# A change to a kernel

A Trainium2 kernel in raw Bass. Each change is traced through the code before it is run; then its result is given, and at the end why.

## The inputs

From the reference program:

~~~python
kernel_name = 'mk_gnn_resnorm_d2_gnn_r8_3ee653'
~~~

The reference program's inputs, by name, type and shape:

~~~text
x: float32 [6250, 64]
src: int32 [200000]
dst: int32 [200000]
edge_type_32: int32 [200000]
edge_weight: float32 [200000]
L0_gnn_weight: float32 [4, 64, 64]
L0_gnn_w_comp: float32 [32, 4]
L0_gnn_bias: float32 [64]
L1_gnn_W: float32 [64, 64]
L1_gnn_b: float32 [64]
~~~

## The kernel

This version passes the check below. Parts that the changes do not touch are left out, as marked.

~~~python
import concourse.bass as bass
from concourse import mybir
from contextlib import ExitStack
N = 6250
E = 200000
D = 64
R = 32
B = 4
P = 128
CH = 8
U = 3
WIN = 44
CHUNKS = -(-E // P)
ITERS = CHUNKS // (CH * U)
TAIL = CHUNKS - ITERS * CH * U
GROUPS = ITERS * U + 1
BLOCKS = -(-CHUNKS // P)
LEFT = CHUNKS - (BLOCKS - 1) * P
TURN = 4
TURNS = -(-BLOCKS // TURN)
STEPS = (ITERS + 1) * U
TILES = -(-N // P)
WB = 107
NPAD = TILES * P + max(WIN, WB)
BATCH_TILES = (7, 7, 7, 7, 7, 6, 4, 4)
BATCHES = len(BATCH_TILES)
BATCH = max(BATCH_TILES)
FIRST_TILE = [sum(BATCH_TILES[:b]) for b in range(BATCHES + 1)]
HALF = B // 2
EXTRA = -(-N // WIN)
DENSE = U * CH
QUAD = 4
QUADS = CH // QUAD
QUARTERS = U * QUADS
DENSE_CHUNKS = ITERS * DENSE
SPREAD = 7
LANE = P // QUAD
LEAST = 91
BLK = TILES * WB
KEYS = TILES * SPREAD
REACH = SPREAD - 1
OWN = SPREAD - 2
OVER = 4
DENSE_OF = [range(s * CH, s * CH + CH) for s in range(U)]
PAIRS = DENSE // 2
NODES_OF = [OWN] * (DENSE - 1) + [SPREAD]
LAST_BANK = (DENSE - 1) % 4
ROUND = 12582912.0
TURNED_AT = (11, 20, 29, 39, 48, 56, 61)
FIRST_APPLIED = TURNED_AT[0]
FIRST_REGULAR = 5
FIRST_STEPS = FIRST_REGULAR * U
TWO_HOTS = (5, 8, 12)
FIRST_KEYS_AT = (2, 4, 10)
LATER_KEYS_AT = (12, 21, 30, 40, 49)
KEY_PIECES = [(0, 1), (1, 4), (5, 10)] + [(15 + 10 * m, 10) for m in range(5)]
MOST_KEYS = 10
CHECKED_AT = TURNED_AT[-1]
OPEN = (8, 18, 27, 36, 46, 54, 59)
QUOTA = {1: (1, 1, 1), 2: (1, 1, 1), 3: (2, 1, 2), 4: (3, 2, 2), 5: (3, 3, 3), 6: (3, 3, 3)}
AHEAD_FROM = 5
SLOT = BATCH * P
EARLY_SLOTS = (TILES - BATCH_TILES[-1]) * P // SLOT
FREED_BY = [min(b for b in range(BATCHES) if FIRST_TILE[b + 1] * P >= (v + 1) * SLOT) for v in range(EARLY_SLOTS)]
BANKS = 4
FETCHES = 4
MIXED_UNTIL = FIRST_REGULAR
FETCH_UNTIL = TURNED_AT[1] + 2
FETCHED = [i for i in range(FETCHES, FETCH_UNTIL) if i % FETCHES == FETCHES - 1]
FETCHED_ROWS = (24, 40, 32, 32)
# ... lines 71 to 76 stand in the diff
def tiles_done(b):
    return FIRST_TILE[batches_done(b)]
def first_hots():
    found, unit = {}, 0
    for step in range(2, FIRST_STEPS):
        found[step] = list(range(unit, unit + (2 if step in TWO_HOTS else 1)))
        unit = found[step][-1] + 1
    assert unit == FIRST_STEPS + 1
    return found
def apart(blocks):
    return [blocks[n] for m in range(0, len(blocks), 4) for n in (m + 1, m + 3, m, m + 2) if n < len(blocks)]
LATE = (4, 6, 14, 16, 18, 28)
NORMS_OF_Y = ((0, 1), (2, 3), (4, 5), (6,), (7,))
def plan_visits():
    steps, waiting = {}, []
    for i in range(ITERS):
        last = max([e for e in QUOTA if TURNED_AT[e] + 2 <= i], default=0)
        if last and i == TURNED_AT[last] + 2:
            seen = 0 if last == 1 else OPEN[last - 1]
            of_entered = [(b, k, k + 1, k == batches_done(b) > 0) for b in apart(range(seen, OPEN[last])) for k in range(batches_done(b), last + 1)]
            of_seen = [(b, last, last + 1, False) for b in apart(range(seen))]
            waiting = of_entered + waiting + of_seen if last >= AHEAD_FROM else waiting + of_seen + of_entered
        for s in range(U):
            n = QUOTA[last][s] if last else 0
            steps[i * U + s], waiting = waiting[:n], waiting[n:]
    late, joined = waiting[:LATE[-1]], [b for b, _, _, _ in waiting[LATE[-1]:]]
    assert all(unit[1:] == (BATCHES - 2, BATCHES - 1, False) for unit in waiting)
    rest = []
    for b in apart(range(TURNED_AT[-1])) + apart(range(TURNED_AT[-1], ITERS)):
        first = batches_done(b) if b >= OPEN[-1] else BATCHES - 1
        if b in joined:
            rest.append((b, BATCHES - 2, BATCHES, False))
        else:
            rest += [(b, k, k + 1, b >= OPEN[-1] and k == first) for k in range(first, BATCHES)]
    return steps, late, rest
VISITS, LEFT_OVER, REST = plan_visits()
UNITS = [unit for step in range(ITERS * U) for unit in VISITS[step]] + LEFT_OVER + REST
BEGUN = [sum(len(VISITS[m]) for m in range(n)) for n in range(ITERS * U + 1)]
REST_AT = len(UNITS) - len(REST)
LATE_AT = BEGUN[-1]
UNIT_WORDS = [(FIRST_TILE[end] - FIRST_TILE[k] + bool(with_partial)) * WB for _, k, end, with_partial in UNITS]
LATE_SLOT = max(UNIT_WORDS[LATE_AT:])
SLOTS = 27
COMPLETES = [max(n for n, (b, _, _, _) in enumerate(REST) if b < at) for at in TURNED_AT]
OVER_AT = 26
TAIL_AT = 40
KEPT_AT = {0: (40, 48), 10: (48, 56), 20: (56, 65)}
TRANSFORM_AFTER = [max(n + 1, OVER_AT + 5 * b + 2) for b, n in enumerate(COMPLETES)]
TAKE_AFTER = [n + 1 for n in TRANSFORM_AFTER]
BEGIN_AFTER = [min(n + 1, len(REST) - 1) for n in TAKE_AFTER]
NORM_AFTER = [min(n + 2, len(REST) - 1) for n in TAKE_AFTER]
EPS = 1e-5
TINY = 1.1754943508222875e-38
assert TAKE_AFTER[-1] <= NORM_AFTER[-1] < len(REST)
assert sum(FETCHED_ROWS) == P and len(FETCHED) <= 32 and FETCHED[-1] < ITERS - 1
assert 0 < TAIL <= CH and FIRST_TILE[-1] == TILES and GROUPS <= 2 * P
assert len(TURNED_AT) == BATCHES - 1 and sum(n for _, n in KEY_PIECES) == ITERS
assert (B * SPREAD) <= LANE and TAIL <= QUAD and N - 1 + WB <= NPAD
LAST = N - (TILES - 1) * P
def gnn_two_layers(nc, x, src, dst, etype, eweight, w0, w_comp, bias0, w1, bias1, out):
    f32 = mybir.dt.float32
    i32 = mybir.dt.int32
    bf16 = mybir.dt.bfloat16
    u8 = mybir.dt.uint8
    f16 = mybir.dt.float16
    ALU = mybir.AluOpType
    ACT = mybir.ActivationFunctionType
    AX = mybir.AxisListType
    table = nc.dram_tensor("x1_table", (TILES * P, D), f32, kind="Internal").ap()
    block_table = nc.dram_tensor("block_table", (ITERS * P, BLK), f32, kind="Internal").ap()
    partial_table = nc.dram_tensor("partial_table", (ITERS * P, WB), f32, kind="Internal").ap()
    edge_arrays = (src, dst, etype, eweight)
    SRC, DST, TYPE, WEIGHT = range(4)
    COLUMN = {SRC: 0, DST: 1, WEIGHT: 2}
    ctx = ExitStack()
    with ctx:
        def sb(name, shape, dt=f32):
            return ctx.enter_context(nc.sbuf_tensor(name, shape, dt))
        def pb(name, shape):
            return ctx.enter_context(nc.psum_tensor(name, shape, f32))
        def sem(name):
            return ctx.enter_context(nc.semaphore(name))
        ident = sb("ident", [P, P])
        ones = sb("ones", [P, P])
        lo = sb("lo", [P, 2])
        hi = sb("hi", [P, 2])
        span = sb("span", [P, 2])
        first_base = sb("first_base", [P, GROUPS])
        base_int = sb("base_int", [1, GROUPS], i32)
        max_span = sb("max_span", [P, 1])
        n_further = sb("n_further", [P, 1])
        no_node = sb("no_node", [P, P], bf16)
        over_of = sb("over_of", [P, 2])
        over_top = sb("over_top", [P, 8])
        over_ok = sb("over_ok", [P, OVER])
        over_chunk = sb("over_chunk", [1, OVER], i32)
        over_node = sb("over_node", [1, OVER], i32)
        over_idx = sb("over_idx", [P, OVER], i32)
        over_weights = sb("over_weights", [P, OVER])
        n_passes = sb("n_passes", [1, 1], i32)
        next_first = sb("next_first", [P, 2, 4], i32)
        worst = sb("worst", [P, 2])
        edges = sb("edges", [P, 3, CHUNKS])
        sources, dests, weights = (edges[:, COLUMN[a], :] for a in (SRC, DST, WEIGHT))
        idx = sb("idx", [P, U, CH], i32)
        gathered_rows = sb("gathered_rows", [P, U, CH, D + 4])
        y_room = gathered_rows[:, 1, :, :].rearrange("p c f -> p (c f)")[:, 0:BATCH * D].rearrange("p (t f) -> p t f", f=D)
        type_rows = sb("type_rows", [P, 2, QUARTERS, P], i32)
        type_hot = sb("type_hot", [P, U, 2, P], bf16)
        chunk_hits = sb("chunk_hits", [P, CH, SPREAD])
        chunk_factors = sb("chunk_factors", [P, 2, CH, LANE])
        window_row = sb("window_row", [P, B, WIN])
        window_keys = sb("window_keys", [P, QUADS, GROUPS])
        places = sb("places", [P, 2, QUADS, B, WIN])
        parts = sb("parts", [P, 2, QUADS, D])
        node_of_row = sb("node_of_row", [P, 1])
        basis_of_row = sb("basis_of_row", [P, 1])
        row_number = sb("row_number", [P, 1])
        tail_local = sb("tail_local", [P, TAIL])
        tail_starts = sb("tail_starts", [P, TAIL])
        offsets_room = sb("offsets_room", [65, ITERS * DENSE], i32)
        offsets = offsets_room[0:1, :].rearrange("p (i j) -> p i j", j=DENSE)
        listed_rows = offsets_room[32:32 + len(FETCHED), 0:P]
        fetched_rows = sb("fetched_rows", [P, D])
        LO_WORDS, NODE_WORDS, KEY_WORDS = 3 * PAIRS * P, PAIRS * KEYS, DENSE_CHUNKS // 2
        first_room = sb("first_room", [P, LO_WORDS + NODE_WORDS + 6 * KEY_WORDS])
        lo_room = first_room[:, 0:LO_WORDS]
        node_room = first_room[:, LO_WORDS:LO_WORDS + NODE_WORDS]
        key_words_at = [LO_WORDS + NODE_WORDS + q * KEY_WORDS for q in range(4)]
        hi_key, lo_key, node_key = (first_room[:, at:at + KEY_WORDS].bitcast(f16).rearrange("p (i j) -> p i j", j=DENSE)
                                    for at in key_words_at[0:3])
        starts = sb("starts", [P, ITERS, DENSE], mybir.dt.int16)
# ... lines 209 to 234 left out
        assert setup_at[0] <= LO_WORDS + NODE_WORDS
# ... lines 236 to 240 left out
        assert hits_at + CH * WIN <= LO_WORDS + NODE_WORDS and KEY_WORDS * 3 >= CHUNKS + GROUPS
# ... lines 242 to 274 left out
        assert (SLOTS - EARLY_SLOTS - n_room_slots) * LATE_SLOT <= LO_WORDS + NODE_WORDS + 6 * KEY_WORDS
# ... lines 276 to 280 left out
        for u, (b, k, end, with_partial) in enumerate(UNITS):
# ... lines 282 to 284 left out
                v = u % sum(freed_by <= opened for freed_by in FREED_BY)
            else:
                v = (EARLY_SLOTS + u - BEGUN[-1]) % SLOTS
            assert UNIT_WORDS[u] <= (SLOT if v < EARLY_SLOTS else LATE_SLOT)
            slot_of.append(v)
            used_last.append(free_at.get(v))
            free_at[v] = u
            loads_of[v] += 32 if with_partial else 16
            loads_until.append(loads_of[v])
        step_of_unit = [step for step in range(ITERS * U) for _ in VISITS[step]]
        loads_at, loads_begun = {step: [] for step in range(ITERS * U)}, 0
        for u in range(BEGUN[-1]):
            freed = (TURNED_AT[FREED_BY[slot_of[u]]] + 1) * U + 1 if used_last[u] is None else step_of_unit[used_last[u]]
            loads_begun = max(loads_begun, freed + 1, step_of_unit[u] - 2, UNITS[u][0] * U + 3 * U)
            assert loads_begun <= step_of_unit[u]
            loads_at[loads_begun].append(u)
        TOGETHER = BATCH * max(len(of) for of in NORMS_OF_Y)
        stats = sb("stats", [P, TOGETHER, 6])
        mean = sb("mean", [P, TOGETHER])
        half_diff = sb("half_diff", [P, TOGETHER])
        var_eps = sb("var_eps", [P, TOGETHER])
        std = sb("std", [P, TOGETHER])
        rstd = sb("rstd", [P, TOGETHER])
        neg_mean_rstd = sb("neg_mean_rstd", [P, TOGETHER])
        inv_deg = sb("inv_deg", [P, TILES])
        deg_scratch = sb("deg_scratch", [P, TILES])
        types_ps = pb("types_ps", [P, 512])
        coefs_ps = pb("coefs_ps", [P, 512])
        turn_ps = [types_ps, coefs_ps]
        partial_ps = coefs_ps[:, 64:64 + WB]
        dve_ps = pb("dve_ps", [P, 512])
        type_of_row = dve_ps[:, 0:1]
        win_iota = dve_ps[:, R:R + WIN]
        key_words = dve_ps[:, R + WIN:R + WIN + KEYS]
        key_iota = key_words.bitcast(f16).rearrange("p (v t) -> p v t", t=2)
        coef_w = dve_ps[:, 420:420 + CH * B].rearrange("p (c b) -> p c b", b=B)
        w_now_words = dve_ps[:, 460:460 + 3 * DENSE // 2].bitcast(i32)
        w_now = dve_ps[:, 460:460 + 3 * DENSE // 2].bitcast(bf16).rearrange("p (w j) -> p w j", w=3)
        key_now = dve_ps[:, 496:496 + QUADS]
        chunk_iota = dve_ps[:, R:R + SPREAD]
        sums_ps = [pb(f"sums_ps{s}", [P, 512]) for s in range(U)]
        node_ps = pb("node_ps", [P, 512])
        visit_ps = [coefs_ps[:, at:at + WB] for at in (176, 284, 392)]
        dense_ps = [pb("dense_ps", [P, 512]), node_ps, types_ps, sums_ps[2]]
        window_ps, parts_ps = sums_ps[0], sums_ps[1]
        over_ps = sums_ps[2]
        over_sums = coefs_ps[0:D, 0:OVER]
        tail_sums = partial_ps[0:D, 0:WIN]
        y_ps = [window_ps, parts_ps]
        x_loaded = sem("x_loaded")
        params_loaded = sem("params_loaded")
        dst_loaded = sem("dst_loaded")
        consts_ready = sem("consts_ready")
        pool_step = sem("pool_step")
        params_zeroed = sem("params_zeroed")
        diag_ready = sem("diag_ready")
        bases_spread = sem("bases_spread")
        passes_ready = sem("passes_ready")
        start_step = sem("start_step")
        bases_read = sem("bases_read")
        base_ready = sem("base_ready")
        base_again = sem("base_again")
        rows_loaded = {a: sem(f"rows_loaded{a}") for a in (SRC, DST, WEIGHT)}
        rows_are_float = {a: sem(f"rows_are_float{a}") for a in (SRC, DST)}
        types_loaded = [sem(f"types_loaded{r}") for r in range(2)]
        type_step = sem("type_step")
        wc_step = sem("wc_step")
        wc_ready = sem("wc_ready")
        sources_ready = sem("sources_ready")
        first_rows_loaded = sem("first_rows_loaded")
        weights_ready = sem("weights_ready")
        acc_zeroed = sem("acc_zeroed")
        rows_turned = sem("rows_turned")
        edges_ready = sem("edges_ready")
        idx_ready = sem("idx_ready")
        gathers_begun = sem("gathers_begun")
        counts_reset = sem("counts_reset")
        passes_begun = sem("passes_begun")
        rows_gathered = [sem(f"rows_gathered{s}") for s in range(U)]
        rows_listed = sem("rows_listed")
        bytes_listed = sem("bytes_listed")
        rows_fetched = [sem(f"rows_fetched{r}") for r in range(2)]
        types_hot = sem("types_hot")
        coefs_ready = sem("coefs_ready")
        hits_ready = sem("hits_ready")
        coefs_weighted = sem("coefs_weighted")
        factors_ready = sem("factors_ready")
        group_summed = sem("group_summed")
        window_added = sem("window_added")
        nodes_out = sem("nodes_out")
        nodes_read = sem("nodes_read")
        h_step = sem("h_step")
        y_preset = sem("y_preset")
        deg_step = sem("deg_step")
        stats_ready = sem("stats_ready")
        norm_step = sem("norm_step")
        var_ready = sem("var_ready")
        std_ready = sem("std_ready")
        norm_ready = sem("norm_ready")
        bias_ready = sem("bias_ready")
        x1_normed = sem("x1_normed")
        y_normed = sem("y_normed")
        normed = [x1_normed, y_normed]
        x1_step = sem("x1_step")
        early_step = sem("early_step")
        early_ready = sem("early_ready")
        x1_turned = sem("x1_turned")
        self_added = sem("self_added")
        upper_cleared = sem("upper_cleared")
        ones_row_set = sem("ones_row_set")
        x1_stored = sem("x1_stored")
        nexts_loaded = sem("nexts_loaded")
        test_step = sem("test_step")
        firsts_ready = sem("firsts_ready")
        row_counted = sem("row_counted")
        rows_known = sem("rows_known")
        keys_spread = sem("keys_spread")
        window_keys_ready = sem("window_keys_ready")
        chunks_local = sem("chunks_local")
        rows_read = sem("rows_read")
        part_copied = sem("part_copied")
        key_taken = sem("key_taken")
        place_ready = sem("place_ready")
        starts_spread = sem("starts_spread")
        windows_known = sem("windows_known")
        starts_copied = sem("starts_copied")
        starts_ready = sem("starts_ready")
        offsets_ready = sem("offsets_ready")
        room_zeroed = sem("room_zeroed")
        room_free = sem("room_free")
        key_step = sem("key_step")
        lo_hots_ready = sem("lo_hots_ready")
        hots_ready = sem("hots_ready")
        key_iota_ready = sem("key_iota_ready")
        weights_taken = sem("weights_taken")
        dense_summed = sem("dense_summed")
        chunk_copied = sem("chunk_copied")
        tail_zeroed = sem("tail_zeroed")
        blocks_stored = [sem(f"blocks_stored{r}") for r in range(2)]
        block_applied = sem("block_applied")
        partial_taken = sem("partial_taken")
        partials_stored = [sem(f"partials_stored{r}") for r in range(2)]
        tail_gathered = sem("tail_gathered")
        tail_weighed = sem("tail_weighed")
        unit_loaded = [sem(f"unit_loaded{v}") for v in range(len(slots))]
        unit_read = sem("unit_read")
        unit_added = sem("unit_added")
        tail_summed = sem("tail_summed")
        tail_added = sem("tail_added")
        over_step = sem("over_step")
        overs_known = sem("overs_known")
        overs_spread = sem("overs_spread")
# ... lines 437 to 445 left out
        WHOLE = 16 * CH
        PER_PASS = [ITERS * WHOLE + (16 * TAIL if s == 0 else 0) for s in range(U)]
        FREE = 2 * U + 1
        FREE_BANKS = 3
        FREE_HOTS = DENSE
# ... lines 451 to 453 left out
        ALL_HOTS = DENSE_CHUNKS + FREE_HOTS
# ... lines 455 to 485 left out
        def load_rows(queue, a):
            to = edge_rows[:, COLUMN[a], :, :] if a == WEIGHT else edge_rows[:, COLUMN[a], :, :].bitcast(i32)
            rows = edge_arrays[a].rearrange("(c e) -> c e", e=P)
            whole = (BLOCKS - 1) * P
            cuts = (0, TURN, BLOCKS - 1) if a == SRC else (0, BLOCKS - 1)
            for t0, t1 in zip(cuts, cuts[1:]):
                loaded = first_rows_loaded if (a, t0) == (SRC, 0) else rows_loaded[a]
                queue.dma_start(to[:, t0:t1, :], rows[t0 * P:t1 * P, :].rearrange("(t p) e -> p t e", p=P)).then_inc(loaded, 16)
            queue.wait_ge(room_zeroed, 1)
            for p0, p1 in even(LEFT):
                queue.dma_start(to[p0:p1, BLOCKS - 1, :], rows[whole + p0:whole + p1, :]).then_inc(rows_loaded[a], 16)
        def load_unit(queue, u):
            b, k, end, with_partial = UNITS[u]
            v = slot_of[u]
            if used_last[u] is not None:
# ... lines 501 to 507 left out
            else:
                queue.wait_ge(dense_summed, ALL_HOTS)
# ... lines 510 to 516 left out
        def _(sp):
# ... lines 518 to 541 left out
            for r in range(2):
                sp.sem_inc(blocks_stored[r], 16)
                sp.sem_inc(partials_stored[r], 16 * FIRST_PARTIAL[r])
            passes = load_passes(sp)
            early = load_early(sp)
            def list_rows():
                of_fetched = src[0:(FETCHED[-1] + 1) * DENSE * P].rearrange("(m e) -> m e", e=FETCHES * DENSE * P)[1:, (FETCHES * DENSE - 1) * P:]
                sp.dma_start(listed_rows, of_fetched).then_inc(rows_listed, 16)
            def fetch_rows(i):
                m, v = divmod(i, FETCHES)
                if m < 1 or m > len(FETCHED):
                    return
                n = m - 1
                if v == 0 and n:
                    sp.wait_ge(rows_read, FETCHED[n - 1] * U + U + FREE)
                first = sum(FETCHED_ROWS[:v])
                for r in range(first, first + FETCHED_ROWS[v], REGISTERS):
                    end = min(r + REGISTERS, first + FETCHED_ROWS[v])
                    _, found = nc.values_load_multi_w_load_instructions(
                        listed_rows[n:n + 1, r:end], engines=[mybir.EngineType.SP], min_val=0, max_val=(N - 1) * D * 4,
                        skip_runtime_bounds_check_because="sources are rows of x, as the reference takes them")
# ... lines 563 to 567 left out
            def load_types(k, i, r):
                sp.wait_ge(types_hot, (k * (ITERS + 1) + i) * U + 1)
                for c in range(4):
                    rows = whole_types[bass.ds(i, 1), :, c, :].rearrange("i q e -> (i q) e").unsqueeze(0).to_broadcast([R, QUARTERS, P])
                    sp.dma_start(type_rows[R * c:R * c + R, r, :, :], rows).then_inc(types_loaded[r], 16)
            def load_last_types(k, r):
                sp.wait_ge(types_hot, (k * (ITERS + 1) + ITERS) * U + 1)
                for c in range(TAIL):
                    sp.dma_start(type_rows[R * c:R * c + R, r, 0, :], last_types[c:c + 1, :].to_broadcast([R, P])).then_inc(types_loaded[r], 16)
                sp.sem_inc(types_loaded[r], TYPE_LOADS - 16 * TAIL)
            def store_block(b, h):
                done = tiles_done(h)
                sp.wait_ge(chunk_copied, b * DENSE + DENSE + FREE_BANKS)
                sp.dma_start(block_table[bass.ds(b * P, P), done * WB:BLK],
                             blocks_out[:, h % 2, done:TILES, :].rearrange("p h w -> p (h w)")).then_inc(blocks_stored[h % 2], 16)
            def store_partial(b, h):
                sp.wait_ge(partial_taken, b + 1)
                sp.dma_start(partial_table[bass.ds(b * P, P), :], partials[:, h % 2, :]).then_inc(partials_stored[h % 2], 16)
            with sp.If(early == 1):
                list_rows()
                for i in range(2):
                    load_types(0, i, i)
                sp.wait_ge(bytes_listed, 1)
                for i in range(FIRST_REGULAR):
                    load_types(0, i + 2, i % 2)
                    fetch_rows(i)
                    store_block(i, i)
                for i in range(FIRST_REGULAR, ITERS):
                    if i < ITERS - 2:
                        load_types(0, i + 2, i % 2)
                    elif i == ITERS - 2:
                        load_last_types(0, i % 2)
                    fetch_rows(i)
                    if tiles_done(i - 1):
                        store_partial(i - 1, i - 1)
                    if i == ITERS - 1:
                        for u in range(LATE_AT, LATE_AT + n_room_slots):
                            load_unit(sp, u)
                    store_block(i, i)
                for u in range(LATE_AT + n_room_slots, LATE_AT + SLOTS):
                    load_unit(sp, u)
                store_partial(ITERS - 1, ITERS - 1)
                for u in range(LATE_AT + SLOTS, len(UNITS)):
                    load_unit(sp, u)
            with sp.If(early == 0):
                with sp.Fori(0, passes) as k:
                    for i in range(2):
                        load_types(k, i, i)
                    with sp.Fori(0, ITERS // 2 - 1) as m:
                        for r in range(2):
                            load_types(k, m * 2 + (r + 2), r)
                    load_types(k, ITERS - 1, 0)
                    load_last_types(k, 1)
                sp.sem_inc(room_free, 1)
            sp.wait_ge(y_normed, BATCHES)
            sp.dma_start(out[FIRST_TILE[-2] * P:(TILES - 1) * P, :].rearrange("(t p) f -> p t f", p=P),
                         h_nodes[:, FIRST_TILE[-2]:TILES - 1, :]).then_inc(y_stored, 16)
            for p0, p1 in even(LAST):
                sp.dma_start(out[(TILES - 1) * P + p0:(TILES - 1) * P + p1, :], h_nodes[p0:p1, TILES - 1, :]).then_inc(y_stored, 16)
            sp.wait_ge(y_stored, 16 * (BATCHES + 2))
        @block.gpsimd
        def _(pool):
            nc.gpsimd.memset(ones[:, 0:P], 1.0).then_inc(pool_step, 1)
            nc.gpsimd.memset(ident[:, :], 0.0).then_inc(pool_step, 1)
            pool.wait_ge(pool_step, 2)
            nc.gpsimd.affine_select(out=ident[:, :], in_=ident[:, :], compare_op=ALU.not_equal, fill=1.0, base=0,
                                    pattern=[[-1, P]], channel_multiplier=1).then_inc(consts_ready, 1)
            nc.gpsimd.iota(row_number[:, :], pattern=[[0, 1]], base=0, channel_multiplier=1,
                           allow_small_or_imprecise_dtypes=True).then_inc(row_counted, 1)
            nc.gpsimd.iota(window_row[:, :, :], pattern=[[0, B], [1, WIN]], base=1, channel_multiplier=0,
                           allow_small_or_imprecise_dtypes=True).then_inc(row_counted, 1)
            nc.gpsimd.iota(places[:, 0, 0, :, :], pattern=[[SPREAD, B], [0, WIN]], base=0, channel_multiplier=0,
                           allow_small_or_imprecise_dtypes=True).then_inc(row_counted, 1)
            nc.gpsimd.iota(type_steps, pattern=[[0, 4], [1, R]], base=0, channel_multiplier=0,
                           allow_small_or_imprecise_dtypes=True).then_inc(consts_ready, 1)
            nc.gpsimd.iota(win_iota_sb[:, :], pattern=[[1, WIN]], base=0, channel_multiplier=0,
                           allow_small_or_imprecise_dtypes=True).then_inc(consts_ready, 1)
            nc.gpsimd.iota(win_steps, pattern=[[WIN, EXTRA]], base=WIN, channel_multiplier=0,
                           allow_small_or_imprecise_dtypes=True).then_inc(consts_ready, 1)
            nc.gpsimd.iota(chunk_number, pattern=[[P * CH, 2], [1, CH]], base=1, channel_multiplier=CH,
                           allow_small_or_imprecise_dtypes=True).then_inc(consts_ready, 1)
# ... lines 649 to 658 stand in the diff
            for s in range(U):
                gather_group(s, s, CH, x[:, :])
            pool.sem_inc(counts_reset, 1)
            early = load_early(pool)
# ... lines 663 to 678 stand in the diff
                pool.wait_ge(group_summed, kk * STEPS + FREE)
                pool.sem_inc(gathers_begun, 1)
                pool.inc_swdge_sem(rows_gathered, PER_PASS, mode="sub")
                pool.drain().then_inc(counts_reset, 1)
            def gather_all(layer, k):
                step0 = (k + passes if layer else k) * STEPS
                rows = table[:, :] if layer else x[:, :]
                if layer:
                    reset_counts(k + passes)
                    for s in range(U):
                        gather_group(step0 + s, s, CH, rows)
                else:
                    with pool.If(k > 0):
                        reset_counts(k)
                        for s in range(U):
                            gather_group(step0 + s, s, CH, rows)
                with pool.Fori(1, ITERS) as i:
                    for s in range(U):
                        gather_group(step0 + i * U + s, s, CH, rows)
                gather_group(step0 + ITERS * U, 0, TAIL, rows)
            with pool.If(early == 0):
                with pool.Fori(0, passes) as k:
                    gather_all(0, k)
            def preset(b):
                ts = tiles_of(b)
                pool.wait_ge(x1_normed, b + 1)
                nc.gpsimd.tensor_tensor(h_nodes[:, ts, :], x_nodes[:, ts, 0:D], bias1_bc[:, :].unsqueeze(1).to_broadcast([P, BATCH_TILES[b], D]),
                                        ALU.add).then_inc(y_preset, 1)
            pool.wait_ge(params_loaded, 16 * N_PARAMS)
            with pool.If(early == 1):
                pool.wait_ge(blocks_stored[0], 16 * ((ITERS + 1) // 2) + 16)
                pool.wait_ge(block_applied, ITERS)
                for b in range(BATCHES):
                    preset(b)
                pool.wait_ge(x1_stored, 16 * BATCHES)
                pool.wait_ge(rows_read, ALL_SUMMED)
                pool.wait_ge(over_weighed, 1)
                for m in range(OVER):
                    pool.indirect_dma_start(gathered_rows[:, 2, m, 0:D], None, table[:, :],
                                            bass.IndirectOffsetOnAxis(ap=over_idx[:, m:m + 1], axis=0)).then_inc(over_gathered, 16)
                for c in range(TAIL):
                    pool.indirect_dma_start(gathered_rows[:, 0, c, 0:D], None, table[:, :],
                                            bass.IndirectOffsetOnAxis(ap=idx[:, 0, c:c + 1], axis=0)).then_inc(tail_gathered, 16)
            with pool.If(early == 0):
                pool.wait_ge(room_free, 1)
                for b in range(BATCHES):
                    preset(b)
                pool.wait_ge(x1_stored, 16 * BATCHES)
                with pool.Fori(0, passes) as k:
                    gather_all(1, k)
        @block.scalar
        def _(act):
            load_rows(act, SRC)
            rows = edge_rows[:, SRC, :, :]
            def take_sources(m):
                t = m * TURN
                n = min(TURN * P, CHUNKS - t * P)
                act.wait_ge(rows_turned, m + 1)
                nc.scalar.copy(sources[:, t * P:t * P + n], turn_ps[m % 2][:, 0:n]).then_inc(sources_ready, 1)
            def index_group(done, step, g, s, chunks, count):
                act.wait_ge(done, slot_is_free(step))
                nc.scalar.copy(idx[:, s, 0:chunks], sources[:, bass.ds(g * CH, chunks)]).then_inc(idx_ready, count)
            act.wait_ge(first_rows_loaded, 16)
            nc.scalar.copy(rows[:, 0:TURN, :], rows[:, 0:TURN, :].bitcast(i32)).then_inc(rows_are_float[SRC], 1)
            take_sources(0)
            act.wait_ge(sources_ready, 1)
            for s in range(U):
                index_group(rows_read, s, s, s, CH, 1)
            edge = P * CH
            act.dma_start(next_first[:, 0, :], dst[edge:edge + P * edge].rearrange("(g e) -> g e", e=edge)[:, 0:4]).then_inc(nexts_loaded, 16)
            last = GROUPS - 2 - P
            act.dma_start(next_first[0:last, 1, :],
                          dst[(P + 1) * edge:(P + 1 + last) * edge].rearrange("(g e) -> g e", e=edge)[:, 0:4]).then_inc(nexts_loaded, 16)
            act.dma_start(next_first[last:last + 1, 1, 0:1],
# ... lines 753 to 756 left out
            nc.scalar.copy(rows[:, TURN:BLOCKS - 1, :], rows[:, TURN:BLOCKS - 1, :].bitcast(i32)).then_inc(rows_are_float[SRC], 1)
            nc.scalar.copy(rows[0:LEFT, BLOCKS - 1, :], rows[0:LEFT, BLOCKS - 1, :].bitcast(i32)).then_inc(rows_are_float[SRC], 1)
            act.wait_ge(rows_loaded[DST], 48)
            rows = edge_rows[:, COLUMN[DST], :, :]
            nc.scalar.copy(rows[:, 0:BLOCKS - 1, :], rows[:, 0:BLOCKS - 1, :].bitcast(i32)).then_inc(rows_are_float[DST], 1)
            nc.scalar.copy(rows[0:LEFT, BLOCKS - 1, :], rows[0:LEFT, BLOCKS - 1, :].bitcast(i32)).then_inc(rows_are_float[DST], 1)
# ... lines 763 to 831 left out
            def copy_chunk(b, h, j, offset):
# ... lines 833 to 835 left out
                act.wait_ge(dense_summed, n + 1 + FREE_HOTS)
# ... lines 837 to 843 left out
            with act.If(early == 1):
# ... lines 845 to 858 left out
                for i in range(FIRST_REGULAR, ITERS):
                    turned = TURNED_AT.index(i - 1) if i - 1 in TURNED_AT else None
                    for s in range(U):
                        if s == 0:
                            begin_block(i, i // 2, i)
                        if turned is not None and s == 1:
                            act.wait_ge(norm_ready, turned + 1)
                        if turned is not None and s == 2:
                            clear_upper(turned)
                        for j, offset in zip(DENSE_OF[s], offsets_of(i, s)):
                            copy_chunk(i, i, j, offset)
                            v = j - DENSE_OF[s].start
                            if turned is not None and s == 2 and v == 0:
# ... lines 872 to 877 left out
                            if turned is not None and s == 1 and v < BATCH_TILES[turned]:
# ... lines 879 to 881 left out
                        if turned is not None and s == 1:
                            store_x1(turned)
                        if turned is not None and s == 2:
# ... lines 885 to 901 left out
            with act.If(early == 0):
                with act.Fori(0, passes) as k:
                    with act.Fori(0, ITERS) as i:
# ... lines 905 to 916 left out
                with act.Fori(0, passes) as k:
                    step0 = (k + passes) * STEPS
                    with act.Fori(0, ITERS) as i:
# ... lines 920 to 929 left out
        def _(pe):
            pe.sem_inc(group_summed, FREE)
            pe.sem_inc(rows_read, FREE)
            pe.sem_inc(dense_summed, FREE_HOTS)
            pe.sem_inc(block_applied, FIRST_APPLIED)
            pe.wait_ge(consts_ready, 1)
            def turn_rows(a, banks):
                for m in banks:
# ... lines 938 to 944 left out
                    for t in range(m * TURN, min(m * TURN + TURN, BLOCKS)):
                        rows = min(P, CHUNKS - t * P)
                        at = t % TURN * P
                        last = nc.tensor.transpose(turn_ps[n % 2][:, at:at + rows], edge_rows[0:rows, COLUMN[a], t, :], ident[0:rows, 0:rows])
# ... lines 949 to 1007 left out
            def sum_chunk(b, h, j):
# ... lines 1009 to 1012 left out
                values = NODES_OF[j] * TILES
                main = dense_ps[j % 4][:, 0:values]
                seam = dense_ps[(j + 1) % 4][:, 0:TILES]
                for w in range(3):
                    last = nc.tensor.matmul(main, lo_hot[:, w, j // 2, :, j % 2], node_hot[:, j // 2, 0:values, j % 2],
                                            start=(j == 0 and w == 0), stop=(w == 2), skip_group_check=True)
                    if w == 0 and (j == LAST_BANK or b == 0 and j < LAST_BANK):
                        nc.tensor.matmul(dense_ps[j % 4][:, values:values + TILES], no_node[:, :], no_node[:, 0:TILES],
                                         start=False, stop=True, skip_group_check=True)
                last.then_inc(dense_summed, 1)
# ... lines 1023 to 1027 left out
            def sum_parts(step, s, q, use, chunks, count, fetched=None, part=None):
                first, end = part or (0, chunks)
                pe.wait_ge(rows_gathered[s], use)
                if fetched is not None and end == chunks:
# ... lines 1032 to 1034 left out
                for c in range(first, end):
                    lane, k = c % QUAD * LANE, c // QUAD
                    rows = fetched_rows[:, :] if fetched is not None and c == chunks - 1 else gathered_rows[:, s, c, 0:D]
                    last = nc.tensor.matmul(parts_ps[lane:lane + LANE, D * k:D * k + D], chunk_factors[:, q, c, :],
                                            rows, start=True, stop=True)
# ... lines 1040 to 1067 left out
            def sum_group(layer, step, s, q, use, chunks, count):
                pe.wait_ge(rows_gathered[s], use)
# ... lines 1070 to 1146 left out
            with pe.If(early == 1):
                def look_up(i, s):
                    look_up_coefs(i * U + s, s, CH, 1)
                def sum_rows(i, s, q, part=None):
                    last = s == U - 1
                    use = i * WHOLE + WHOLE - 16 * sum(last and at <= i for at in FETCHED)
                    sum_parts(i * U + s, s, q, use, CH, 1, FETCHED.index(i) if last and i in FETCHED else None, part)
# ... lines 1154 to 1182 left out
                for i in range(FIRST_REGULAR, ITERS):
# ... lines 1184 to 1186 left out
                    for s in range(U):
# ... lines 1188 to 1194 left out
                        if turns is not None and s == 1:
                            pe.wait_ge(nodes_read, turns + 1)
                        if turned is not None and s == 2:
# ... lines 1198 to 1220 left out
                        if turns is not None and s == 0:
                            pe.wait_ge(window_added, (i - 1) * U + 1 + FREE)
                            transform(0, turns, parts_ps)
                        if turned is not None and s > 0:
# ... lines 1225 to 1239 left out
                sum_parts(ITERS * U, 0, 1, ITERS * WHOLE + 16 * TAIL, TAIL, U)
# ... lines 1241 to 1262 left out
            with pe.If(early == 0):
                pe.wait_ge(starts_copied, 1)
                with pe.Fori(0, passes) as k:
                    pe.wait_ge(counts_reset, k + 1)
                    pe.sem_inc(passes_begun, 1)
                    with pe.Fori(0, ITERS) as i:
                        for s in range(U):
                            look_up_coefs(k * STEPS + i * U + s, s, CH, 1)
                            sum_group(0, k * STEPS + i * U + s, s, s % 2, i * WHOLE + WHOLE, CH, 1)
                    look_up_coefs(k * STEPS + ITERS * U, 0, TAIL, U)
                    sum_group(0, k * STEPS + ITERS * U, 0, 0, ITERS * WHOLE + 16 * TAIL, TAIL, U)
# ... lines 1274 to 1283 left out
                with pe.Fori(0, passes) as k:
                    kk = k + passes
                    pe.wait_ge(counts_reset, kk + 1)
                    pe.sem_inc(passes_begun, 1)
                    with pe.Fori(0, ITERS) as i:
                        for s in range(U):
                            sum_group(1, kk * STEPS + i * U + s, s, s % 2, i * WHOLE + WHOLE, CH, 1)
                    sum_group(1, kk * STEPS + ITERS * U, 0, 0, ITERS * WHOLE + 16 * TAIL, TAIL, U)
# ... lines 1292 to 1297 left out
        def _(dve):
# ... lines 1299 to 1307 left out
            dve.sem_inc(window_added, FREE)
            dve.sem_inc(chunk_copied, FREE_BANKS)
            dve.sem_inc(hots_ready, 1)
            dve.sem_inc(place_ready, 1)
            dve.sem_inc(part_copied, 1)
            dve.sem_inc(types_hot, FREE_TYPES)
            dve.sem_inc(partial_taken, FIRST_APPLIED)
            dve.sem_inc(coefs_weighted, 1)
            dve.sem_inc(factors_ready, 1)
# ... lines 1317 to 1419 left out
            whole = GROUPS - 1
            dve.wait_ge(keys_spread, 1)
            nc.vector.scalar_tensor_tensor(window_keys[:, :, 0:whole], window_ps[:, 0:QUADS * GROUPS].rearrange("p (k g) -> p k g", g=GROUPS)[:, :, 0:whole],
                                           node_of_row[:, 0:1], first_base[:, 0:whole].unsqueeze(1).to_broadcast([P, QUADS, whole]), ALU.add, ALU.subtract)
            nc.vector.scalar_tensor_tensor(window_keys[0:TAIL * LANE, 0, whole:GROUPS], window_ps[0:TAIL * LANE, whole:GROUPS],
                                           node_of_row[0:TAIL * LANE, 0:1], first_base[0:TAIL * LANE, whole:GROUPS], ALU.add,
# ... lines 1426 to 1495 left out
            def make_keys(piece):
# ... lines 1497 to 1522 left out
                assert at[0] == KEY_STEPS
            def make_hots(b, s):
# ... lines 1525 to 1528 left out
                def compared(values):
                    return key_iota[:, 0:values, :].unsqueeze(1).to_broadcast([P, q1 - q0, values, 2])
                def keys(array, values):
                    of_pairs = array[:, bass.ds(b, 1), j0:j1].rearrange("p i (q t) -> p (i q) t", t=2)
                    return of_pairs.unsqueeze(2).to_broadcast([P, q1 - q0, values, 2])
# ... lines 1534 to 1540 left out
                dve.wait_ge(dense_summed, n + min(j1 + 1, DENSE))
                nc.vector.tensor_tensor(lo_hot[:, 2, q0:q1, :, :], compared(P), keys(lo_key, P), ALU.is_equal).then_inc(lo_hots_ready, 1)
                nc.vector.tensor_tensor(carry_hot[:, q0:q1, :, :], compared(TILES), keys(hi_key, TILES), ALU.is_equal)
                for a, e in ((q0, q1),) if j1 < DENSE else ((q0, q1 - 1), (q1 - 1, q1)):
                    values = max(NODES_OF[2 * a:2 * e]) * TILES
                    of_pairs = node_key[:, bass.ds(b, 1), 2 * a:2 * e].rearrange("p i (q t) -> p (i q) t", t=2)
                    nc.vector.tensor_tensor(node_hot[:, a:e, 0:values, :], key_iota[:, 0:values, :].unsqueeze(1).to_broadcast([P, e - a, values, 2]),
                                            of_pairs.unsqueeze(2).to_broadcast([P, e - a, values, 2]), ALU.is_equal)
# ... lines 1549 to 1553 left out
            def compare_types(k, use, r, s, chunks, count):
                halves, rows = -(-chunks // 4), min(chunks, 4) * R
                dve.wait_ge(types_loaded[r], (k * TYPE_TURNS + use + 1) * TYPE_LOADS)
                nc.vector.tensor_tensor(type_hot[0:rows, s, 0:halves, :], type_rows[0:rows, r, 2 * s:2 * s + halves, :],
                                        type_of_row[0:rows, :].unsqueeze(2).to_broadcast([rows, halves, P]),
# ... lines 1559 to 1623 left out
            def first_windows(done):
                whole = (GROUPS - 1) * CH
                nc.vector.tensor_copy(base[:, :], first_base[0:1, :]).then_inc(done, 1)
                nc.vector.tensor_copy(base_int[:, :], first_base[0:1, :]).then_inc(done, 1)
                nc.vector.tensor_tensor(local_dst[:, 0:whole].rearrange("p (g c) -> p g c", c=CH),
                                        dests[:, 0:whole].rearrange("p (g c) -> p g c", c=CH),
                                        first_base[:, 0:GROUPS - 1].unsqueeze(2).to_broadcast([P, GROUPS - 1, CH]),
                                        ALU.subtract).then_inc(done, 1)
                nc.vector.tensor_tensor(local_dst[:, whole:CHUNKS], dests[:, whole:CHUNKS],
# ... lines 1633 to 1662 left out
            def end_norm(layer, b):
# ... lines 1664 to 1673 left out
                if b < (len(NORMS_OF_Y) if layer else BATCHES) - 1:
                    step(nc.vector.scalar_tensor_tensor(neg_mean_rstd[:, of], mean[:, of], -1.0, rstd[:, of], ALU.mult, ALU.mult), 11)
                    dve.sem_inc(norm_ready, 1)
# ... lines 1677 to 1707 left out
            def take_y(b, bank):
# ... lines 1709 to 1711 left out
                rows = bank[:, 0:n * (D + 1)].rearrange("p (t f) -> p t f", t=n)
                invert_degs(inv_deg[:, ts], rows[:, :, D], deg_scratch[:, ts], 3 * b)
                nc.vector.tensor_tensor(y_room[:, 0:n, :], rows[:, :, 0:D], inv_deg[:, tiles_of(b)].unsqueeze(2).to_broadcast([P, n, D]), ALU.mult).then_inc(nodes_read, 1)
# ... lines 1715 to 1727 left out
            with dve.If(early == 1):
# ... lines 1729 to 1779 left out
                def list_over():
                    dve.wait_ge(over_step, 6)
                    _, chunks = nc.values_load_multi_w_load_instructions(
                        over_chunk[0:1, 0:OVER], engines=[mybir.EngineType.DVE], min_val=0, max_val=DENSE_CHUNKS - 1,
                        skip_runtime_bounds_check_because="a chunk's number is one of 1 to DENSE_CHUNKS, or 0 where none is listed")
# ... lines 1785 to 1794 left out
                def add_over(u):
                    _, nodes = nc.values_load_multi_w_load_instructions(
                        over_node[0:1, 0:OVER], engines=[mybir.EngineType.DVE], min_val=0, max_val=N + SPREAD,
                        skip_runtime_bounds_check_because="a node of a listed chunk is one of N, and the first chunk's first stands where none is listed")
# ... lines 1799 to 1821 left out
                for i in range(FIRST_REGULAR, ITERS):
# ... lines 1823 to 1825 left out
                    for s in range(U):
                        step = i * U + s
                        if s == 1 and turns is not None:
# ... lines 1829 to 1836 left out
                        if s == 0 and turned is not None:
# ... lines 1838 to 1842 left out
                        if s == 0 and turns is not None:
# ... lines 1844 to 1848 left out
                        if s == 1 and turns is not None:
                            begin_norm(0, turns)
                        if i == FIRST_REGULAR + 1 and s == 0:
# ... lines 1852 to 1908 left out
            with dve.If(early == 0):
# ... lines 1910 to 1913 left out
                with dve.Fori(0, passes) as k:
                    step0 = k * STEPS
                    with dve.Fori(0, ITERS // 2) as m:
# ... lines 1917 to 1942 left out
                with dve.Fori(0, passes) as k:
                    step0 = (k + passes) * STEPS
                    with dve.Fori(0, ITERS) as i:
# ... lines 1946 to 1975 left out
~~~

## The check

Each version is built for the chip and then run in the instruction-level simulator with its race detector on. The run must end, and the outputs must be finite and agree with the reference within bounds. A version can fail by a data race, a semaphore race, a deadlock, NaN or inf, wrong values, a read of memory that it has not written, or a refusal by the build. The simulator fills memory that was never written with NaN and refuses most reads of bytes that still belong to an earlier tile.

## Change 1, to the kernel above

~~~diff
--- before.py
+++ after.py
@@ -71,6 +71,7 @@
 REGISTERS = 16
 NEAR = 4
 KEPT = 8
+IN_FLIGHT = 2
 KEPT_FROM = ITERS * U - 5
 def batches_done(b):
     return sum(at <= b for at in TURNED_AT)
@@ -649,10 +650,12 @@
             nc.gpsimd.memset(gathered_rows[:, :, :, D:D + 1], 1.0).then_inc(consts_ready, 1)
             nc.gpsimd.iota(key_iota_f, pattern=[[1, KEYS], [0, 2]], base=0, channel_multiplier=0,
                            allow_small_or_imprecise_dtypes=True).then_inc(consts_ready, 1)
-            def gather_group(step, s, chunks, rows):
+            def gather_group(step, s, chunks, rows, landed=None):
                 pool.wait_ge(idx_ready, step + 1)
                 pool.sem_inc(gathers_begun, 1)
                 for j in range(chunks):
+                    if landed is not None and j >= IN_FLIGHT:
+                        pool.wait_ge(rows_gathered[s], landed + 16 * (j - IN_FLIGHT + 1))
                     pool.indirect_dma_start(gathered_rows[:, s, j, 0:D], None, rows,
                                             bass.IndirectOffsetOnAxis(ap=idx[:, s, j:j + 1], axis=0)
                                             ).then_inc(rows_gathered[s], 16)
@@ -663,16 +666,25 @@
             with pool.If(early == 1):
                 def gather_iter(m, v, chunks):
                     for s in range(U):
-                        gather_group(m * (FETCHES * U) + (v * U + s), s, chunks[s], x[:, :])
+                        landed = (m * FETCHES + v) * WHOLE
+                        if s == U - 1:
+                            landed = m * (FETCHES * WHOLE - 16) + (v * WHOLE + 16)
+                        gather_group(m * (FETCHES * U) + (v * U + s), s, chunks[s], x[:, :], landed)
                 whole, but_one = (CH, CH, CH), (CH, CH, CH - 1)
                 for v in range(1, FETCHES):
-                    gather_iter(0, v, whole)
-                with pool.Fori(1, len(FETCHED) + 1) as m:
+                    for s in range(U):
+                        gather_group(v * U + s, s, CH, x[:, :], v * WHOLE)
+                for v in range(FETCHES):
+                    gather_iter(1, v, but_one if v == FETCHES - 1 else whole)
+                with pool.Fori(2, len(FETCHED) + 1) as m:
                     for v in range(FETCHES):
                         gather_iter(m, v, but_one if v == FETCHES - 1 else whole)
                 with pool.Fori(FETCHED[-1] + 1, ITERS) as i:
                     for s in range(U):
-                        gather_group(i * U + s, s, CH, x[:, :])
+                        landed = i * WHOLE
+                        if s == U - 1:
+                            landed = i * WHOLE - 16 * len(FETCHED)
+                        gather_group(i * U + s, s, CH, x[:, :], landed)
                 gather_group(ITERS * U, 0, TAIL, x[:, :])
             passes = load_passes(pool)
             def reset_counts(kk):
~~~

### Trace

1. Hunks in order.
 - Constants: `IN_FLIGHT = 2` is added; no memory.
 - `gather_group`: a new argument `landed` and, for `j >= IN_FLIGHT`, a GpSimd wait on `rows_gathered[s]` at `landed + 16 * (j - IN_FLIGHT + 1)` before gather j. It touches semaphores `rows_gathered[0..2]`; the buffers `gathered_rows` and `idx` are unchanged.
 - `gather_iter`: computes `landed` per group, with a separate formula for `s == U - 1`.
 - The early loops: iterations 1 to 3 become direct calls, m = 1 is peeled, the loop starts at 2, and the loop from `FETCHED[-1] + 1` passes `landed`.

2. Constants. CHUNKS = ceil(200000/128) = 1563, CH * U = 24, ITERS = 65, TAIL = 3, `WHOLE = 16 * CH` = 128. `FETCH_UNTIL` = 20 + 2 = 22, so `FETCHED` holds the i from 4 to 21 with i % 4 = 3: 7, 11, 15, 19, four entries. m therefore runs 1 to 4, and the last loop runs i = 20 to 64.

3. Does the peeling keep the set of gathers? Before: iterations 1 to 3, then m = 1 to 4 with v = 0 to 3 (iterations 4 to 19), then 20 to 64. After: iterations 1 to 3, m = 1 by hand, m = 2 to 4, then 20 to 64. The step is `m * 12 + v * 3 + s`, and for m = 1, v = 0, s = 0 it is 12 = 4 * U. The third slot still gets 7 chunks at v = 3. Same gathers, same order.

4. Are the thresholds right? For s = 0 and 1 the base at iteration i is 128 * i: m = 1, v = 0 gives 512 after four groups of 128. For s = 2, m = 1, v = 0 gives 496 + 16 = 512, and no group has been shortened yet. At m = 2, v = 0 it gives 992 + 16 = 1008 = 8 * 128 - 16, one shortened group (iteration 7). At m = 4, v = 3 it gives 1984 + 400 = 2384 = 19 * 128 - 48, three shortened groups. At i = 20 the base is 2560 - 64 = 2496, four shortened groups. At i = 64 it is 8192 - 64 = 8128. These agree with PE's `use = i * WHOLE + WHOLE - 16 * sum(last and at <= i for at in FETCHED)`, taken one group earlier.

5. Can a threshold be unreachable, and so hang? At group i, j = 2 asks for base + 16 while gathers 0 and 1 have been issued, 32 in all. At j = 7 it asks for base + 96 with seven gathers issued, 112. For the short group the last wait is j = 6, base + 80 with six issued, 96. No gather depends on a later one, so every value is reached. GpSimd holding back later gathers only delays PE, whose full count still arrives. No deadlock.

6. Is the semaphore already at the base when the group begins? GpSimd first passes `idx_ready` at step + 1. ScalarE raises that in `index_group` after `act.wait_ge(done, slot_is_free(step))`; the printed early setup passes `rows_read`. The definition of `slot_is_free` and the later calls are left out, but their purpose, and PE's `pe.wait_ge(rows_gathered[s], use)` ahead of the matmuls, put the previous group's full count first. The base is then exact, and only the present group's increments are outstanding.

7. Operands. `wait_ge` on GpSimd with a loop expression is the form `pool.wait_ge(idx_ready, step + 1)` already takes inside `Fori`. The new values are products and sums of the same kind. The tail and the early == 0 path pass no `landed`, so they gain no waits. `inc_swdge_sem(rows_gathered, PER_PASS, mode="sub")` is on the other path, behind `early == 0`, so the reset does not meet the new waits.

8. Which increments satisfy a new wait? Take iteration 1, s = 0, base 128. Gather 0 and gather 1 are issued back to back, each with `.then_inc(rows_gathered[s], 16)`. Before gather 2 the wait is for 144. Gather 0 alone gives 144; gather 1 alone gives 144 too; so does a mix of parts of both. For j = 3 the wait is 160 while gathers 0, 1 and 2 have been issued, 176 possible: any two of the three could meet it unless completions are ordered.

9. Is the completion order fixed by the queue? All gathers go out on GpSimd's queue. The Trainium skill, on DMA bandwidth and descriptors, states that a DMA runs on up to 16 engines that finish independently, that nothing orders DMAs across those engines, and that when two DMAs in flight share one semaphore, a wait for the first one's count can be met by the later one's early increments. So issue order does not settle which gather a wait of 144 has seen. The wait is met by different increments.

10. Does any neighbour close this? Between gather 0 and gather 1 there is no wait, since `j >= IN_FLIGHT` begins at 2; with one in flight the wait would be exact. The earlier PE wait asked only for the total of the group, with the next group held behind `idx_ready`, so it was exact. Other waits follow that discipline: `first_rows_loaded` is split from `rows_loaded[SRC]`, `blocks_stored`, `partials_stored` and `types_loaded` come in pairs, and `unit_loaded` has one per slot. The new waits are the printed ones that stop part-way through outstanding DMAs of a single semaphore.

11. Does data go wrong as well? Each gather writes its own slot `gathered_rows[:, s, j, 0:D]`, and nothing reads a slot on the strength of the partial wait; PE still waits for the whole count. Values and memory order stay as they were. The fault lies only in the semaphore's meaning.

12. Weighing. Counts, loop cover and progress all hold, and no memory access is newly exposed. What remains is the wait at base + 16 * (j - 1) with two or more gathers outstanding on one semaphore, present at the first early group and on every schedule. The forecast is a semaphore race reported there. The doubt is whether the detector treats gathers of one software queue as completing in order, in which case the version would pass.

Verdict before the run: it fails with a semaphore race (chance of passing: 30 in 100).

### Result

The version failed with a semaphore race.

~~~text
SemaphoreRace: Pool (I-2804) waits for semaphore $133 rows_gathered0 >= 144, which can be met by Pool (I-2798) (incremented it to 144) and also by Pool (I-2801) (incremented it to 160): on hardware the wait may pass after either.
~~~

## Trying a fix

Steps 8 and 10 found this: `rows_gathered0 >= 144` is 128 + 16 at j = 2, and either I-2798 (to 144) or I-2801 (to 160) may meet it. A repair must count every gather issued, so it waits after each pair and keeps the limit of two.

~~~diff
--- before.py
+++ after.py
@@ -655,6 +655,6 @@
                 pool.sem_inc(gathers_begun, 1)
                 for j in range(chunks):
-                    if landed is not None and j >= IN_FLIGHT:
-                        pool.wait_ge(rows_gathered[s], landed + 16 * (j - IN_FLIGHT + 1))
+                    if landed is not None and j > 0 and j % IN_FLIGHT == 0:
+                        pool.wait_ge(rows_gathered[s], landed + 16 * j)
                     pool.indirect_dma_start(gathered_rows[:, s, j, 0:D], None, rows,
                                             bass.IndirectOffsetOnAxis(ap=idx[:, s, j:j + 1], axis=0)
~~~

Waits now fall at j = 2, 4 and 6 for base + 32, + 64 and + 96, exactly the increments issued by then; later gathers are ordered after the wait. The seven-chunk groups reach + 96 too, so no wait is unreachable. The risk is the left-out `slot_is_free`: if the previous group were not ordered before `idx_ready`, its increments would mix in. PE's full-count wait makes that unlikely, so a pass is expected. Chance of passing: 88 in 100.

The patched version passed the check.

The pass confirms that waits at j = 2, 4 and 6 for the total issued clear the race; the patched version was not run on a chip. It cures the fault. "A repair must count every gather issued" is too strong: separate semaphores for gathers in flight would also do. "The limit of two" holds per semaphore, in the groups that pass `landed`, and not across the three. Given up is the sliding window: both gathers of a pair land before the next starts.

## Why change 1 failed

An increment that a wait did not count is safe when it is ordered after the wait or after the increments that the wait counted; gather 1's is ordered after neither. The Trainium skill's page on DMA bandwidth and descriptors states that nothing orders DMAs across the engines. In the first kernel PE waits for the whole count. By the code, the values on a chip would not be harmed, since PE still needs the full count. The limit of two would not be kept for certain: parts of gathers 0 and 1 can make up 144 while both are outstanding, and gather 2 then starts. This is not run.

The trace in hindsight. The forecast was right. Steps 8 and 9 decided it, and both hold. Step 6 rested on the left-out `slot_is_free` and later calls; the finding does not need it, since the message shows the first group with the new waits. The patched version's pass agrees with it and with the bases of step 4. Step 12's doubt is settled: the detector does not take gathers of one software queue as completing in order. Step 11's view that only the count's meaning is at fault is not contradicted by the runs.

To carry over. When a change adds a wait for part of the count that several outstanding DMAs add to one semaphore, check whether more than one of them can supply that value; a wait for the whole outstanding total does not have this ambiguity.
